# A change to a kernel

A Trainium2 kernel in raw Bass. Each change is traced through the code before it is run; then its result is given, and at the end why.

## The inputs

From the reference program:

~~~python
kernel_name = 'mk_adaln_ffn_d2_seqx_r8_5d6784'
~~~

The reference program's inputs, by name, type and shape:

~~~text
x: float32 [128, 32, 512]
cond_128: float32 [128, 128]
fside_S_0: float32 [32]
L0_cond_W0: float32 [128, 128]
L0_cond_b0: float32 [128]
L0_cond_W1: float32 [128, 128]
L0_cond_b1: float32 [128]
L0_cond_W2: float32 [128, 8]
L0_cond_b2: float32 [8]
L0_cond_weight: float32 [8, 32, 32, 1]
L0_cond_bias_k: float32 [8, 32]
L0_ffn_W_up: float32 [512, 512]
L0_ffn_gate_w: float32 [4, 512]
L0_ffn_expert_bias: float32 [4]
L0_ffn_lora_A: float32 [4, 8, 512]
L0_ffn_lora_B: float32 [4, 512, 8]
L1_cond_weight: float32 [32, 8, 9]
L1_cond_c_weight: float32 [32, 128]
L1_ffn_W_base: float32 [512, 512]
L1_ffn_b_base: float32 [512]
L1_ffn_W_gate: float32 [8, 512]
L1_ffn_A: float32 [8, 16, 512]
L1_ffn_B: float32 [8, 512, 16]
~~~

## The kernel

This version passes the check below. Parts that the changes do not touch are left out, as marked.

~~~python
from contextlib import ExitStack
import concourse.bass as bass
from concourse import mybir
ALU = mybir.AluOpType
ACT = mybir.ActivationFunctionType
AX_X = mybir.AxisListType.X
F32 = mybir.dt.float32
F32R = mybir.dt.float32r
U32 = mybir.dt.uint32
P = 128
B = 128
C = 32
H = 512
SPT = P // C
NT = B // SPT
NQ = 4
NM = H // NQ
KC = H // P
E0, R0 = 4, 8
Z0 = E0 * R0
E1, R1 = 8, 16
KATT = 8
TAPS = 9
GROUPS = 4
GC = C // GROUPS
SLOTS = TAPS + NQ - 1
PAD = NM + 2
HALF = H // 2
L0W = H + Z0 + E0
L1W = HALF + P + E1
XQ = 16 * SPT
EARLY = 4 * P
REST = 3
LOWEST = -3.4028234663852886e38
def adaln_ffn(nc, x, cond, fside, W0, b0, W1, b1, W2, b2, wmix, bias_k, w_up, gate_w,
# ... lines 36 to 38 left out
    rows_dram = nc.dram_tensor("agg_rows", [B * C], F32, kind="Internal").ap()
    with ExitStack() as ctx:
        def sb(name, shape, dt=F32):
            return ctx.enter_context(nc.sbuf_tensor(name, shape, dt))
        def sem(name):
            return ctx.enter_context(nc.semaphore(name))
        def bank(name, banks=1):
            return ctx.enter_context(nc.psum_tensor(name, [P, banks, 512], F32))
        ps_mix, ps_conv, ps_turn, ps_ct = (bank(n) for n in ("ps_mix", "ps_conv", "ps_turn", "ps_ct"))
        ps_up, ps_base = bank("ps_up", 2), bank("ps_base", 2)
# ... lines 49 to 54 left out
        wup_raw, wbase_raw = sb("wup_raw", [P, NQ, H]), sb("wbase_raw", [P, KC, H])
        ga_raw, a1_raw, g1_raw = sb("ga_raw", [Z0 + E0, H]), sb("a1_raw", [P, H]), sb("g1_raw", [E1, H])
        lb_raw, b1m_raw = sb("lb_raw", [P, E0, NQ, R0]), sb("b1m_raw", [P, E1, NQ, R1])
        ident = sb("ident", [P, P])
# ... lines 59 to 70 left out
        biasT = sb("biasT", [P, B])
        att_b = sb("att_b", [P, NT, KATT])
        wmix_t = sb("wmix_t", [P, C, KATT])
        rows = sb("rows", [P, B * C])
        up_hi, up_lo = sb("up_hi", [P, KC, L0W], F32R), sb("up_lo", [P, KC, L0W], F32R)
        base_hi = sb("base_hi", [P, NQ, 2, L1W], F32R)
        base_lo = sb("base_lo", [P, NQ, 2, L1W], F32R)
        lb_w, lb_tmp = sb("lb_w", [3 * Z0, H], F32R), sb("lb_tmp", [3 * Z0, H], F32R)
        b1_hi, b1_lo = sb("b1_hi", [P, H], F32R), sb("b1_lo", [P, H], F32R)
        taps = sb("taps", [C, GROUPS, GC, TAPS + 2 * (NQ - 1)])
        taps_q = sb("taps_q", [C, SLOTS, C, NQ])
        conv_hi, conv_lo = sb("conv_hi", [P, SLOTS, C], F32R), sb("conv_lo", [P, SLOTS, C], F32R)
        wmix_rep = sb("wmix_rep", [C, KATT, SPT, C])
        lane_rep = sb("lane_rep", [P, SPT, C])
        lb_rep = sb("lb_rep", [P, NQ, 3, E0, R0])
        b1m_t = sb("b1m_t", [P, NQ, E1, R1])
# ... lines 87 to 92 left out
        zT = sb("zT", [3 * Z0, P], F32R)
        x1p = sb("x1p", [P, NQ, NM])
        x1b = sb("x1b", [P, 2, H])
        xq = sb("xq", [P, SPT, PAD])
        xq_hi, xq_lo = sb("xq_hi", [P, SPT, PAD], F32R), sb("xq_lo", [P, SPT, PAD], F32R)
        c32, c_hi, c_lo = sb("c32", [P, SPT, NM]), sb("c_hi", [P, NQ, P], F32R), sb("c_lo", [P, NQ, P], F32R)
# ... lines 99 to 101 left out
        hw = sb("hw", [P, E1, R1])
        hT_hi, hT_lo = sb("hT_hi", [P, P], F32R), sb("hT_lo", [P, P], F32R)
        ot = sb("ot", [P, 2, H])
        in_cond, in_mlp = sem("in_cond"), [sem(f"in_mlp{n}") for n in range(3)]
        in_mix, in_bias, in_ctx, in_conv = sem("in_mix"), sem("in_bias"), sem("in_ctx"), sem("in_conv")
        in_rows, in_b1 = sem("in_rows"), sem("in_b1")
        in_up, in_base = [sem("in_up0"), sem("in_up1")], sem("in_base")
        in_small0, in_a1, in_fside, in_gate = sem("in_small0"), sem("in_a1"), sem("in_fside"), sem("in_gate")
        x_in = [sem("x_in0"), sem("x_in1")]
        rows_out, rows_in = sem("rows_out"), [sem("rows_in0"), sem("rows_in_rest")]
        xq_in, stored = sem("xq_in"), [sem("stored0"), sem("stored1")]
        ident_zero, ident_ready, consts_ready = sem("ident_zero"), sem("ident_ready"), sem("consts_ready")
        wctx_turned, wctx_copied, table_loaded = sem("wctx_turned"), sem("wctx_copied"), sem("table_loaded")
# ... lines 115 to 121 left out
        aggb_ready, ctx_ready, attb_ready = sem("aggb_ready"), sem("ctx_ready"), sem("attb_ready")
        wmix_turned, wmix_ready, conv_turned, conv_ready = (sem("wmix_turned"), sem("wmix_ready"),
                                                            sem("conv_turned"), sem("conv_ready"))
        convhi_ready = sem("convhi_ready")
        wmix_copied, lane_copied, lb_copied, b1_copied = (sem("wmix_copied"), sem("lane_copied"),
                                                          sem("lb_copied"), sem("b1_copied"))
        fill_done, fill_hi, fill_lo = sem("fill_done"), sem("fill_hi"), sem("fill_lo")
        prod_done, gsum_done, mixw_done = sem("prod_done"), sem("gsum_done"), sem("mixw_done")
        mix_done, y32_done, yhi_done, ylo_done = sem("mix_done"), sem("y32_done"), sem("yhi_done"), sem("ylo_done")
        up_done, gate0_step, z_ready, zt_done, zT_ready = (sem("up_done"), sem("gate0_step"), sem("z_ready"),
                                                           sem("zt_done"), sem("zT_ready"))
        upgate_done, basegate_done = sem("upgate_done"), sem("basegate_done")
        lb_done, x1_done, x1b_done = sem("lb_done"), sem("x1_done"), sem("x1b_done")
        xqhi_done, xqlo_done, ct_done = sem("xqhi_done"), sem("xqlo_done"), sem("ct_done")
        conv_done, c32_done, chi_done, clo_done = sem("conv_done"), sem("c32_done"), sem("chi_done"), sem("clo_done")
        base_done, gate1_step, m81_ready, e2_ready, hw_done = (sem("base_done"), sem("gate1_step"), sem("m81_ready"),
                                                               sem("e2_ready"), sem("hw_done"))
        zhi_done, slots_ready = sem("zhi_done"), sem("slots_ready")
        ht_done, hthi_done, htlo_done = sem("ht_done"), sem("hthi_done"), sem("htlo_done")
        delta_done, out_done = sem("delta_done"), sem("out_done")
        fills = []
# ... lines 143 to 145 left out
                          up_hi[:, :, cols], up_lo[:, :, cols]))
        ga = [ga_raw[:, k * P:(k + 1) * P] for k in range(KC)]
        fills.append(((in_small0, 48), ga, KC, Z0 + E0, up_hi[:, :, H:L0W], up_lo[:, :, H:L0W]))
        LB_FILL = len(fills)
        fills.append(((lb_copied, 1), [lb_rep[:, q].rearrange("m a e r -> m (a e r)")
                                        for q in range(NQ)], NQ, NM, None, None))
        fills.append(((in_gate, 16), [g1_raw[:, q:H:NQ] for q in range(NQ)], NQ, E1,
                      base_hi[:, :, 0, HALF + P:L1W], base_lo[:, :, 0, HALF + P:L1W]))
        for q in range(NQ):
            fills.append(((in_base, 32), [wbase_raw[:, dc, q:H:NQ] for dc in range(KC)], KC, P,
                          base_hi[:, q, :, 0:HALF].rearrange("m j (k d) -> m j k d", k=2),
                          base_lo[:, q, :, 0:HALF].rearrange("m j (k d) -> m j k d", k=2)))
        fills.append(((in_a1, 16), [a1_raw[:, q:H:NQ] for q in range(NQ)], NQ, P,
                      base_hi[:, :, 0, HALF:HALF + P], base_lo[:, :, 0, HALF:HALF + P]))
        fills.append(((b1_copied, 1), [b1m_t[:, q].rearrange("m e r -> m (e r)") for q in range(NQ)], NQ, NM,
                      b1_hi[:].rearrange("p (m q) -> p q m", q=NQ), b1_lo[:].rearrange("p (m q) -> p q m", q=NQ)))
        NF = len(fills)
        NF0 = LB_FILL + 1
        NF1, NF2 = NF0 + 1, NF0 + 1 + NQ
        bank_of = [ps_up[:, 0], ps_up[:, 1], ps_base[:, 0], ps_base[:, 1], ps_ct[:, 0], ps_turn[:, 0],
                   ps_mix[:, 0, SLOTS * C:], ps_base[:, 0], ps_base[:, 1], ps_ct[:, 0], ps_conv[:, 0],
                   ps_base[:, 0], ps_base[:, 1]]
        bank_free = [None, None, None, None, (wmix_ready, 1), None,
                     (y32_done, 1), (fill_lo, 3), (fill_lo, 4), (fill_lo, 5), (ctx_ready, 1),
                     (fill_lo, 8), (fill_lo, 9)]
        assert len(bank_of) == len(bank_free) == NF
        def fill_bank(n, parts=P):
            _, _, cnt, width, hi, _ = fills[n]
            v = bank_of[n][0:parts, 0:cnt * width].rearrange("p (k d) -> p k d", k=cnt)
            if hi is not None and len(hi.shape) == 4:
                v = v.rearrange("p (j k) d -> p j k d", j=2)
            return v
        def once(tile):
            return not isinstance(tile, int) or 0 <= tile < NT
        def after(eng, sem, count):
            if not isinstance(count, int) or count > 0:
                eng.wait_ge(sem, count)
        FIRST, LAST = 4, NT - 2
        STEPS = NT + 2
        def iterate(eng, body):
            for i in range(FIRST):
                body(i, i % 2)
            with eng.Fori(FIRST // 2, LAST // 2) as pair:
                body(pair * 2, 0)
                body(pair * 2 + 1, 1)
            for i in range(LAST, STEPS):
                body(i, i % 2)
        def pair_count(i, par, off):
            return (i + (off - (par + off) % 2)) * 8 + 16
        def position_major(c):
            return c[:].rearrange("m p (b o) -> m b p o", b=SPT)
        block = ctx.enter_context(nc.Block())
        @block.sync
        def _(sp):
            def load_x(t, par):
                sp.dma_start(xt[:, par], x_rows[bass.ds(t * P, P), :]).then_inc(x_in[par], 16)
            def load_base(half):
                k2 = slice(half * KC // 2, (half + 1) * KC // 2)
                sp.dma_start(wbase_raw[:, k2], w_base.rearrange("(k p) h -> p k h", p=P)[:, k2])\
                    .then_inc(in_base, 16)
            sp.dma_start(cond_s[:], cond).then_inc(in_cond, 16)
            sp.dma_start(W0_s[:], W0).then_inc(in_mlp[0], 16)
            sp.dma_start(b0_s[:], b0.rearrange("(p a) -> p a", a=1)).then_inc(in_mlp[0], 16)
            sp.dma_start(W1_s[:], W1).then_inc(in_mlp[1], 16)
            sp.dma_start(b1_s[:], b1.rearrange("(p a) -> p a", a=1)).then_inc(in_mlp[1], 16)
            sp.dma_start(W2_s[:], W2).then_inc(in_mlp[2], 16)
            sp.dma_start(b2_s[:], b2.partition_broadcast(P)).then_inc(in_mlp[2], 16)
            sp.dma_start(biask_s[:], bias_k).then_inc(in_bias, 16)
            sp.dma_start(wmix_s[:], wmix.rearrange("k o i a -> o k (i a)")).then_inc(in_mix, 16)
            for half in range(2):
                q2 = slice(half * NQ // 2, (half + 1) * NQ // 2)
                sp.dma_start(wup_raw[:, q2], w_up.rearrange("(m q) h -> m q h", q=NQ)[:, q2])\
                    .then_inc(in_up[half], 16)
                if half == 0:
                    load_x(0, 0)
# ... lines 221 to 230 left out
            for q in range(NQ):
                sp.dma_start(fside_s[q * C:(q + 1) * C], fside.rearrange("(o a) -> o a", a=1))\
                    .then_inc(in_fside, 16)
            sp.dma_start(a1_raw[:], a1.rearrange("e r d -> (e r) d")).then_inc(in_a1, 16)
            sp.dma_start(bbase_s[:], b_base.partition_broadcast(P)).then_inc(in_rows, 16)
            def body(i, par):
                if once(i):
                    sp.wait_ge(x1_done, i + 1)
                    after(sp, xqlo_done, i)
                    for b in range(SPT):
                        sp.dma_start(xq[:, b, 1:1 + NM], x1p[b * C:(b + 1) * C]).then_inc(xq_in, 16)
                    if not isinstance(i, int) or i + 2 < NT:
                        load_x(i + 2, par)
                if isinstance(i, int) and i < REST:
                    part = (B * C - EARLY) // REST
                    cols = slice(EARLY + i * part, B * C if i == REST - 1 else EARLY + (i + 1) * part)
                    sp.dma_start(rows[:, cols], rows_dram[cols].partition_broadcast(P)).then_inc(rows_in[1], 16)
                if once(i - 2):
                    sp.wait_ge(out_done, i - 1)
                    sp.dma_start(out_rows[bass.ds((i - 2) * P, P), :], ot[:, par]).then_inc(stored[par], 16)
            iterate(sp, body)
            for par in range(2):
                sp.wait_ge(stored[par], 16 * (NT // 2))
        @block.gpsimd
        def _(pool):
            pool.memset(ident[:], 0.0).then_inc(ident_zero, 1)
            pool.wait_ge(ident_zero, 1)
            pool.affine_select(out=ident[:], in_=ident[:], compare_op=ALU.not_equal, fill=1.0, base=0,
                               pattern=[[-1, P]], channel_multiplier=1).then_inc(ident_ready, 1)
            pool.dma_start(ga_raw[0:Z0], lora_a.rearrange("e r h -> (e r) h")).then_inc(in_small0, 16)
            pool.dma_start(ga_raw[Z0:Z0 + E0], gate_w).then_inc(in_small0, 16)
            pool.dma_start(lb_raw[:].rearrange("m e q r -> m e (q r)"),
                           lora_b.rearrange("e (m q) r -> m e (q r)", q=NQ)).then_inc(in_small0, 16)
# ... lines 264 to 269 left out
            def make_prod(t):
                after(pool, gsum_done, t * 2)
                pool.tensor_tensor(prod[:], wmix_t[:], att_b[:, bass.ds(t, 1), :].to_broadcast([P, C, KATT]),
                                   ALU.mult).then_inc(prod_done, 1)
# ... lines 274 to 277 left out
            pool.wait_ge(attb_ready, 1)
            pool.wait_ge(wmix_ready, 1)
            make_prod(0)
            make_prod(1)
            pool.dma_start(b1m_raw[:].rearrange("m e q r -> m e (q r)"),
                           bb1.rearrange("e (m q) r -> m e (q r)", q=NQ)).then_inc(in_b1, 16)
            pool.wait_ge(y32_done, 1)
            pool.wait_ge(yhi_done, 1)
            pool.tensor_tensor(y_lo[:], y32[:], y_hi[:], ALU.subtract).then_inc(ylo_done, 1)
            pool.wait_ge(in_b1, 16)
            pool.tensor_copy(b1m_t[:], b1m_raw[:].rearrange("m e q r -> m q e r")).then_inc(b1_copied, 1)
            def body(i, par):
                if once(i - 1):
                    pool.wait_ge(xqhi_done, i)
                    pool.wait_ge(xq_in, i * XQ)
                    pool.tensor_tensor(xq_lo[:], xq[:], xq_hi[:], ALU.subtract).then_inc(xqlo_done, 1)
                if once(i + 2):
                    make_prod(i + 2)
                if once(i + 1):
                    pool.wait_ge(y32_done, i + 2)
                    pool.wait_ge(yhi_done, i + 2)
                    pool.tensor_tensor(y_lo[:], y32[:], y_hi[:], ALU.subtract).then_inc(ylo_done, 1)
                if isinstance(i, int) and i == 0:
                    pool.wait_ge(in_rows, 32)
                if once(i):
                    pool.wait_ge(x1_done, i + 1)
                    after(pool, out_done, i - 1)
                    pool.tensor_tensor(x1b[:, par].rearrange("p (m q) -> p m q", q=NQ),
                                       x1p[:].rearrange("p q m -> p m q"),
                                       bbase_s[:].rearrange("p (m q) -> p m q", q=NQ),
                                       ALU.add).then_inc(x1b_done, 1)
            iterate(pool, body)
        @block.scalar
        def _(act):
            act.wait_ge(ident_ready, 1)
            act.activation(h1T[:, 0:1], ident[:, 0:1], ACT.Gelu).then_inc(table_loaded, 1)
            act.wait_ge(in_mlp[0], 32)
            act.wait_ge(mlp_done, 1)
            act.wait_ge(table_loaded, 1)
            act.activation(h1T[:], ps_mix[:, 0, 0:P], ACT.Gelu, bias=b0_s[:, 0:1]).then_inc(gelu_done, 1)
            act.wait_ge(in_mlp[1], 32)
            act.wait_ge(mlp_done, 2)
            act.activation(h2T[:], ps_mix[:, 0, 0:P], ACT.Gelu, bias=b1_s[:, 0:1]).then_inc(gelu_done, 1)
            act.activation(ex[:, 0:1], ident[:, 0:1], ACT.Exp).then_inc(table_loaded, 1)
            def high_part(n):
                act.wait_ge(fill_done, n + 1)
                if n == LB_FILL:
                    v = fill_bank(n, 3 * Z0)
                    act.activation(lb_w[0:2 * Z0].rearrange("p (k d) -> p k d", k=NQ), v[0:2 * Z0],
                                   ACT.Copy).then_inc(fill_hi, 1)
                    act.activation(lb_tmp[2 * Z0:].rearrange("p (k d) -> p k d", k=NQ), v[2 * Z0:],
                                   ACT.Copy).then_inc(fill_hi, 1)
                else:
                    act.activation(fills[n][4], fill_bank(n), ACT.Copy).then_inc(fill_hi, 1)
            def y_high(t):
                act.wait_ge(y32_done, t + 1)
                act.activation(y_hi[:], y32[:], ACT.Copy).then_inc(yhi_done, 1)
            act.wait_ge(att_step, 3)
            act.wait_ge(table_loaded, 2)
            act.activation(ex[:], lg[:], ACT.Exp, bias=negm[:, 0:1], accum_out=exsum[:, 0:1]).then_inc(exp_done, 1)
            act.wait_ge(taps_ready, 1)
            for q in range(NQ):
# ... lines 340 to 343 left out
                high_part(n)
            y_high(0)
            high_part(LB_FILL)
            act.wait_ge(conv_turned, 1)
            act.activation(conv_hi[:], ps_mix[:, 0, 0:SLOTS * C].rearrange("p (s o) -> p s o", s=SLOTS),
                           ACT.Copy).then_inc(convhi_ready, 1)
            high_part(NF0)
            def body(i, par):
                if once(i - 2):
                    act.wait_ge(m81_ready, i - 1)
                    act.activation(e2[:], m81[:, 0:1], ACT.Exp, bias=m81[:, 1:2], scale=-1.0).then_inc(e2_ready, 1)
                if once(i - 1):
                    if isinstance(i, int) and i == 1:
                        act.wait_ge(consts_ready, 3)
                    act.wait_ge(xq_in, i * XQ)
                    after(act, conv_done, i - 1)
                    act.activation(xq_hi[:], xq[:], ACT.Copy).then_inc(xqhi_done, 1)
                if once(i - 2):
                    act.wait_ge(ht_done, i - 1)
                    act.activation(hT_hi[:], ps_turn[:, 0, 0:P], ACT.Copy).then_inc(hthi_done, 1)
                if isinstance(i, int) and i == 0:
                    high_part(NF1)
                    high_part(NF1 + 1)
                if once(i):
                    act.wait_ge(zt_done, i + 1)
                    act.activation(zT[:], ps_turn[0:3 * Z0, 0, 0:P], ACT.Copy).then_inc(zhi_done, 1)
                if isinstance(i, int) and i == 0:
                    for n in range(NF1 + 2, NF2):
                        high_part(n)
                if once(i - 1):
                    act.wait_ge(ct_done, i)
                    for half in range(2):
                        q2 = slice(half * NQ // 2, (half + 1) * NQ // 2)
                        act.activation(position_major(c_hi)[:, :, q2],
                                       ps_ct[:, 0].rearrange("m (b p o) -> m b p o", b=SPT, p=NQ)[:, :, q2],
                                       ACT.Copy).then_inc(chi_done, 1)
                if once(i + 1):
                    y_high(i + 1)
                if isinstance(i, int) and i == 0:
                    for n in range(NF2, NF):
                        high_part(n)
            iterate(act, body)
        @block.vector
        def _(dve):
# ... lines 388 to 398 left out
            def low_part(n):
                dve.wait_ge(fill_hi, n + 1 + (n >= LB_FILL))
                if n == LB_FILL:
                    dve.tensor_tensor(lb_w[2 * Z0:].rearrange("p (k d) -> p k d", k=NQ),
                                      fill_bank(n, 3 * Z0)[2 * Z0:],
                                      lb_tmp[2 * Z0:].rearrange("p (k d) -> p k d", k=NQ),
                                      ALU.subtract).then_inc(fill_lo, 1)
                else:
                    dve.tensor_tensor(fills[n][5], fill_bank(n), fills[n][4], ALU.subtract).then_inc(fill_lo, 1)
            def mix_sums(t, half):
                if half == 0:
                    dve.wait_ge(prod_done, t + 1)
                o2 = slice(half * C // 2, (half + 1) * C // 2)
                dve.tensor_reduce(gsum[:, o2], prod[:, o2], AX_X, ALU.add).then_inc(gsum_done, 1)
            def mix_blocks(t, half):
                if half == 0:
                    dve.wait_ge(gsum_done, t * 2 + 2)
                    after(dve, mix_done, t)
                b2 = slice(half * SPT // 2, (half + 1) * SPT // 2)
                dve.tensor_tensor(mix_w[:, b2], gsum[:].unsqueeze(1).to_broadcast([P, SPT // 2, C]),
                                  quad[:, b2].unsqueeze(2).to_broadcast([P, SPT // 2, C]), ALU.mult)\
                    .then_inc(mixw_done, 1)
            def y_sum(t):
                if isinstance(t, int) and t == EARLY // P:
                    dve.wait_ge(rows_in[1], 16 * REST)
                dve.wait_ge(mix_done, t + 1)
                after(dve, ylo_done, t)
                dve.tensor_tensor(y32[:], ps_mix[:, 0].rearrange("p (k r) -> p k r", k=KC),
                                  rows[:, bass.ds(t * P, P)].unsqueeze(1).to_broadcast([P, KC, P]),
                                  ALU.add).then_inc(y32_done, 1)
# ... lines 429 to 460 left out
            dve.wait_ge(aggb_done, 1)
            dve.tensor_copy(agg_b[:], ps_mix[:, 0, 0:C]).then_inc(aggb_ready, 1)
            dve.wait_ge(wmix_turned, 1)
            dve.tensor_copy(wmix_t[:], ps_ct[:, 0, 0:KATT * C].rearrange("p (k o) -> p o k", k=KATT))\
# ... lines 465 to 473 left out
            low_part(1)
            dve.wait_ge(wctx_turned, 1)
            dve.tensor_copy(wctxT[:], ps_conv[:, 0, 0:C].unsqueeze(1).to_broadcast([P, NQ, C])).then_inc(wctx_copied, 1)
            low_part(2)
            dve.wait_ge(rows_in[0], 16)
            y_sum(0)
            for n in range(3, NF0):
                low_part(n)
            dve.wait_ge(ctx_done, 1)
            dve.wait_ge(in_fside, 64)
            dve.tensor_scalar(biasT[:], ps_conv[:, 0, 0:B], fside_s[:, 0:1], None, ALU.add).then_inc(ctx_ready, 1)
            dve.wait_ge(convhi_ready, 1)
            dve.wait_ge(fill_hi, NF0 + 2)
            dve.tensor_tensor(conv_lo[:], ps_mix[:, 0, 0:SLOTS * C].rearrange("p (s o) -> p s o", s=SLOTS),
                              conv_hi[:], ALU.subtract).then_inc(conv_ready, 1)
            low_part(NF0)
            dve.wait_ge(in_rows, 32)
            def turned_low(t):
                dve.wait_ge(hthi_done, t + 1)
                dve.tensor_tensor(hT_lo[:], ps_turn[:, 0, 0:P], hT_hi[:], ALU.subtract).then_inc(htlo_done, 1)
            def x1_sum(t, par):
                dve.wait_ge(lb_done, t + 1)
                after(dve, xq_in, t * XQ)
                after(dve, x1b_done, t)
                dve.tensor_tensor(x1p[:].rearrange("p (j q) m -> p j q m", j=2),
                                  ps_up[:, :, 0:HALF].rearrange("p j (q m) -> p j q m", q=2),
                                  xt[:, par].rearrange("p (m j q) -> p j q m", j=2, q=2), ALU.add)\
                    .then_inc(x1_done, 1)
            def z_low(t):
                dve.wait_ge(zhi_done, t + 1)
                dve.tensor_tensor(zT[Z0:2 * Z0], ps_turn[Z0:2 * Z0, 0, 0:P], zT[Z0:2 * Z0], ALU.subtract)\
                    .then_inc(zT_ready, 1)
            G1 = 5
            G0 = 3
            slots = ps_base[:, 0, L1W:L1W + E1]
            def body(i, par):
                if once(i - 2):
                    t = i - 2
                    logits = ps_base[:, 0, HALF + P:L1W]
# ... lines 513 to 520 left out
                    dve.wait_ge(e2_ready, t + 1)
                    dve.tensor_scalar(den[:], e2[:], 1.0, None, ALU.add).then_inc(gate1_step, 1)
                    dve.wait_ge(gate1_step, t * G1 + 1)
                    dve.scalar_tensor_tensor(r1[:], slots, ix1[:, 1:2], e2[:].to_broadcast([P, E1]),
# ... lines 525 to 562 left out
                if once(i):
                    z_low(i)
                final = isinstance(i, int) and i == NT - 1
                if final:
                    x1_sum(i, par)
                if once(i - 1):
                    dve.wait_ge(conv_done, i)
                    after(dve, ct_done, i - 1)
                    for half in range(2):
                        b2 = slice(half * SPT // 2, (half + 1) * SPT // 2)
                        dve.tensor_tensor(c32[:, b2], ps_conv[:, 0].rearrange("p (b m) -> p b m", b=SPT)[:, b2],
                                          biasT[:, bass.ds((i - 1) * SPT + half * (SPT // 2), SPT // 2)].unsqueeze(2)
                                          .to_broadcast([P, SPT // 2, NM]), ALU.add).then_inc(c32_done, 1)
                if once(i - 2):
                    dve.wait_ge(delta_done, i - 1)
                    dve.wait_ge(x1b_done, i - 1)
                    after(dve, stored[par], pair_count(i, par, -4))
                    dve.tensor_tensor(ot[:, par].rearrange("p (j d) -> p j d", j=2), ps_base[:, :, 0:HALF],
                                      x1b[:, par].rearrange("p (j d) -> p j d", j=2), ALU.add)\
                        .then_inc(out_done, 1)
                if once(i) and not final:
                    x1_sum(i, par)
                if once(i - 1):
                    dve.wait_ge(chi_done, i * 2)
                    dve.tensor_tensor(position_major(c_lo),
                                      ps_ct[:, 0].rearrange("m (b p o) -> m b p o", b=SPT, p=NQ),
                                      position_major(c_hi), ALU.subtract).then_inc(clo_done, 1)
                if once(i + 1):
                    y_sum(i + 1)
                if isinstance(i, int) and i == 0:
                    for n in range(NF1 + 2, NF):
                        low_part(n)
                    dve.wait_ge(consts_ready, 1)
                    dve.wait_ge(fill_lo, NF)
                    dve.tensor_copy(slots, iota8[:]).then_inc(slots_ready, 1)
            iterate(dve, body)
        @block.tensor
        def _(pe):
            pe.wait_ge(ident_ready, 1)
            def fill(n):
                load, blocks, cnt, width, _, _ = fills[n]
                pe.wait_ge(*load)
                if bank_free[n]:
                    pe.wait_ge(*bank_free[n])
                for k, src in enumerate(blocks):
                    rows_in_, cols = src.shape[0], width
                    outp = 3 * Z0 if n == LB_FILL else P
                    mm = pe.transpose(bank_of[n][0:outp, k * cols:(k + 1) * cols], src,
                                      ident[0:rows_in_, 0:rows_in_])
                mm.then_inc(fill_done, 1)
# ... lines 613 to 638 left out
            def turn_hw(t):
                pe.wait_ge(hw_done, t + 1)
                pe.wait_ge(zT_ready, t + 2 if once(t + 1) else NT)
                pe.transpose(ps_turn[:, 0, 0:P], hw[:].rearrange("p e r -> p (e r)"), ident[:])\
                    .then_inc(ht_done, 1)
            def turn_z(t):
                pe.wait_ge(z_ready, t + 1)
                after(pe, htlo_done, t - 1)
                after(pe, zT_ready, t)
                pe.transpose(ps_turn[0:3 * Z0, 0, 0:P],
                             zm[:].rearrange("p a z -> p (a z)"),
                             ident[:]).then_inc(zt_done, 1)
            def lora_delta(t):
                pe.wait_ge(zT_ready, t + 1)
                for j in range(2):
                    mm = pe.matmul(ps_up[:, j, 0:HALF], zT[:], lb_w[:, j * HALF:(j + 1) * HALF],
                                   start=False, stop=True, skip_group_check=True)
                mm.then_inc(lb_done, 1)
            def mix(t, par):
                pe.wait_ge(x_in[par], pair_of_x(t, par))
                pe.wait_ge(mixw_done, (t + 1) * 2)
                if isinstance(t, int) and t == 1:
                    pe.wait_ge(conv_ready, 1)
                    pe.wait_ge(fill_lo, NF1)
                for k in range(KC):
                    mm = pe.matmul(ps_mix[:, 0, k * P:(k + 1) * P], xt[:, par, k * P:(k + 1) * P],
                                   mix_w[:].rearrange("p b o -> p (b o)"), start=True, stop=True)
                mm.then_inc(mix_done, 1)
            def pair_of_x(t, par):
                return (t - par) * 8 + 16
            fill(0)
            fill(1)
            pe.wait_ge(in_ctx, 16)
            pe.wait_ge(attb_ready, 1)
            pe.transpose(ps_conv[:, 0, 0:C], wctx_s[:], ident[0:C, 0:C]).then_inc(wctx_turned, 1)
            fill(2)
            pe.wait_ge(aggb_ready, 1)
            mix(0, 0)
            pe.wait_ge(wctx_copied, 1)
            pe.matmul(ps_conv[:, 0, 0:B], wctxT[:].rearrange("c p o -> c (p o)"), condT[:], start=True, stop=True)\
                .then_inc(ctx_done, 1)
            for n in range(3, NF1):
                fill(n)
            pe.wait_ge(taps_ready, 1 + NQ)
            for s in range(SLOTS):
                mm = pe.transpose(ps_mix[:, 0, s * C:(s + 1) * C],
                                  taps_q[:, SLOTS - 1 - s].rearrange("o c q -> o (c q)"), ident[0:C, 0:C])
            mm.then_inc(conv_turned, 1)
            pe.wait_ge(fill_lo, LB_FILL)
            def body(i, par):
                if once(i):
                    pe.wait_ge(yhi_done, i + 1)
                    after(pe, x1_done, i)
                    for j, cols, done in ((1, slice(HALF, L0W), upgate_done), (0, slice(0, HALF), up_done)):
# ... lines 693 to 699 left out
                        for k in range(KC):
                            mm = pe.matmul(into, y_lo[:, k], up_hi[:, k, cols], start=False,
                                           stop=(k == KC - 1), skip_group_check=True)
                        mm.then_inc(done, 1)
                if isinstance(i, int) and i == 0:
                    for n in range(NF1, NF2):
                        fill(n)
                    pe.wait_ge(fill_lo, NF0)
                if isinstance(i, int) and i == 1:
                    pe.wait_ge(consts_ready, 3)
                    pe.wait_ge(fill_lo, NF)
                    pe.wait_ge(slots_ready, 1)
                final = isinstance(i, int) and i == NT - 1
                last = isinstance(i, int) and i >= NT
                if once(i - 2) and not last:
                    turn_hw(i - 2)
                if once(i - 1):
                    pe.wait_ge(xqhi_done, i)
                    after(pe, c32_done, (i - 1) * 2)
                    for part, (rhs, weights) in enumerate(((xq_hi, (conv_hi, conv_lo)), (xq_lo, (conv_hi,)))):
                        if part == 1:
                            if last:
                                turn_hw(i - 2)
                            if final:
                                lora_delta(i)
# ... lines 725 to 727 left out
                        for w in weights:
# ... lines 729 to 734 left out
                            if final and part == 0 and w is conv_hi:
                                turn_z(i)
                    mm.then_inc(conv_done, 1)
                elif last:
                    turn_hw(i - 2)
                if once(i) and not once(i - 1):
                    turn_z(i)
                if once(i - 2):
                    pe.wait_ge(hthi_done, i - 1)
                    for n, (lhs, w) in enumerate(((hT_hi, b1_hi), (hT_hi, b1_lo), (hT_lo, b1_hi))):
                        if n == 2:
                            pe.wait_ge(htlo_done, i - 1)
                        for j in range(2):
                            mm = pe.matmul(ps_base[:, j, 0:HALF], lhs[:], w[:, j * HALF:(j + 1) * HALF],
                                           start=False, stop=(n == 2), skip_group_check=True)
                    mm.then_inc(delta_done, 1)
                if once(i) and not final:
                    lora_delta(i)
                if once(i - 1):
                    after(pe, clo_done, i - 1)
                    for b in range(SPT):
                        if b % (SPT // 2) == 0:
                            pe.wait_ge(c32_done, (i - 1) * 2 + 1 + b // (SPT // 2))
                        mm = pe.transpose(ps_ct[:, 0, b * P:(b + 1) * P], c32[:, b], ident[:])
                    mm.then_inc(ct_done, 1)
                if once(i + 1):
                    mix(i + 1, 1 - par)
                if isinstance(i, int) and i == 0:
                    for n in range(NF2, NF):
                        fill(n)
                if once(i - 1):
                    after(pe, out_done, i - 1)
                    for j, width, done in ((0, L1W, basegate_done), (1, HALF, base_done)):
                        for q in range(NQ):
                            if j == 0 and q % (NQ // 2) == 0:
                                pe.wait_ge(chi_done, (i - 1) * 2 + 1 + q // (NQ // 2))
                            for w in (base_hi, base_lo):
                                pe.matmul(ps_base[:, j, 0:width], c_hi[:, q], w[:, q, j, 0:width],
                                          start=(q == 0 and w is base_hi), stop=False, skip_group_check=True)
                        if j == 0:
                            pe.wait_ge(clo_done, i)
                        for q in range(NQ):
                            mm = pe.matmul(ps_base[:, j, 0:width], c_lo[:, q], base_hi[:, q, j, 0:width],
                                           start=False, stop=(q == NQ - 1), skip_group_check=True)
                        mm.then_inc(done, 1)
            iterate(pe, body)
_INS = ['x', 'cond_128', 'fside_S_0', 'L0_cond_W0', 'L0_cond_b0', 'L0_cond_W1', 'L0_cond_b1', 'L0_cond_W2',
# ... lines 782 to 784 left out
def kernel(**inputs):
# ... lines 786 to 791 left out
    for name in _INS:
        a = _np.ascontiguousarray(inputs[name])
        arrays[f"in_{name}"] = a
        args.append(nc.dram_tensor(f"in_{name}", a.shape, _mybir.dt.from_np(a.dtype), kind="ExternalInput").ap())
    out = nc.dram_tensor("out_x", (B, C, H), F32, kind="ExternalOutput")
# ... lines 797 to 799 left out
~~~

## The check

Each version is built for the chip and then run in the instruction-level simulator with its race detector on. The run must end, and the outputs must be finite and agree with the reference within bounds. A version can fail by a data race, a semaphore race, a deadlock, NaN or inf, wrong values, a read of memory that it has not written, or a refusal by the build. The simulator fills memory that was never written with NaN and refuses most reads of bytes that still belong to an earlier tile.

## Change 1, to the kernel above

~~~diff
--- before.py
+++ after.py
@@ -77,6 +77,7 @@
         base_lo = sb("base_lo", [P, NQ, 2, L1W], F32R)
         lb_w, lb_tmp = sb("lb_w", [3 * Z0, H], F32R), sb("lb_tmp", [3 * Z0, H], F32R)
         b1_hi, b1_lo = sb("b1_hi", [P, H], F32R), sb("b1_lo", [P, H], F32R)
+        base_p, a1_p, g1_p = sb("base_p", [P, KC, H]), sb("a1_p", [P, H]), sb("g1_p", [E1, H])
         taps = sb("taps", [C, GROUPS, GC, TAPS + 2 * (NQ - 1)])
         taps_q = sb("taps_q", [C, SLOTS, C, NQ])
         conv_hi, conv_lo = sb("conv_hi", [P, SLOTS, C], F32R), sb("conv_lo", [P, SLOTS, C], F32R)
@@ -126,6 +127,7 @@
         wmix_copied, lane_copied, lb_copied, b1_copied = (sem("wmix_copied"), sem("lane_copied"),
                                                           sem("lb_copied"), sem("b1_copied"))
         fill_done, fill_hi, fill_lo = sem("fill_done"), sem("fill_hi"), sem("fill_lo")
+        basep_ready, a1p_ready, g1p_ready = sem("basep_ready"), sem("a1p_ready"), sem("g1p_ready")
         prod_done, gsum_done, mixw_done = sem("prod_done"), sem("gsum_done"), sem("mixw_done")
         mix_done, y32_done, yhi_done, ylo_done = sem("mix_done"), sem("y32_done"), sem("yhi_done"), sem("ylo_done")
         up_done, gate0_step, z_ready, zt_done, zT_ready = (sem("up_done"), sem("gate0_step"), sem("z_ready"),
@@ -149,25 +151,26 @@
         LB_FILL = len(fills)
         fills.append(((lb_copied, 1), [lb_rep[:, q].rearrange("m a e r -> m (a e r)")
                                         for q in range(NQ)], NQ, NM, None, None))
-        fills.append(((in_gate, 16), [g1_raw[:, q:H:NQ] for q in range(NQ)], NQ, E1,
-                      base_hi[:, :, 0, HALF + P:L1W], base_lo[:, :, 0, HALF + P:L1W]))
-        for q in range(NQ):
-            fills.append(((in_base, 32), [wbase_raw[:, dc, q:H:NQ] for dc in range(KC)], KC, P,
-                          base_hi[:, q, :, 0:HALF].rearrange("m j (k d) -> m j k d", k=2),
-                          base_lo[:, q, :, 0:HALF].rearrange("m j (k d) -> m j k d", k=2)))
-        fills.append(((in_a1, 16), [a1_raw[:, q:H:NQ] for q in range(NQ)], NQ, P,
+        for k in range(KC):
+            cols = slice(k * P, (k + 1) * P)
+            fills.append(((basep_ready, KC), [base_p[:, dc, cols] for dc in range(KC)], KC, P,
+                          base_hi[:, k, :, 0:HALF].rearrange("m j (k d) -> m j k d", k=2),
+                          base_lo[:, k, :, 0:HALF].rearrange("m j (k d) -> m j k d", k=2)))
+        fills.append(((a1p_ready, 1), [a1_p[:, k * P:(k + 1) * P] for k in range(KC)], KC, P,
                       base_hi[:, :, 0, HALF:HALF + P], base_lo[:, :, 0, HALF:HALF + P]))
         fills.append(((b1_copied, 1), [b1m_t[:, q].rearrange("m e r -> m (e r)") for q in range(NQ)], NQ, NM,
                       b1_hi[:].rearrange("p (m q) -> p q m", q=NQ), b1_lo[:].rearrange("p (m q) -> p q m", q=NQ)))
+        fills.append(((g1p_ready, 1), [g1_p[:, k * P:(k + 1) * P] for k in range(KC)], KC, E1,
+                      base_hi[:, :, 0, HALF + P:L1W], base_lo[:, :, 0, HALF + P:L1W]))
         NF = len(fills)
-        NF0 = LB_FILL + 1
-        NF1, NF2 = NF0 + 1, NF0 + 1 + NQ
+        NF1 = LB_FILL + 1
+        NF2 = NF1 + KC
         bank_of = [ps_up[:, 0], ps_up[:, 1], ps_base[:, 0], ps_base[:, 1], ps_ct[:, 0], ps_turn[:, 0],
-                   ps_mix[:, 0, SLOTS * C:], ps_base[:, 0], ps_base[:, 1], ps_ct[:, 0], ps_conv[:, 0],
-                   ps_base[:, 0], ps_base[:, 1]]
+                   ps_base[:, 0], ps_base[:, 1], ps_ct[:, 0], ps_conv[:, 0],
+                   ps_base[:, 0], ps_base[:, 1], ps_ct[:, 0]]
         bank_free = [None, None, None, None, (wmix_ready, 1), None,
-                     (y32_done, 1), (fill_lo, 3), (fill_lo, 4), (fill_lo, 5), (ctx_ready, 1),
-                     (fill_lo, 8), (fill_lo, 9)]
+                     (fill_lo, 3), (fill_lo, 4), (fill_lo, 5), (ctx_ready, 1),
+                     (fill_lo, 7), (fill_lo, 8), (fill_lo, 9)]
         assert len(bank_of) == len(bank_free) == NF
         def fill_bank(n, parts=P):
             _, _, cnt, width, hi, _ = fills[n]
@@ -246,7 +249,7 @@
                     cols = slice(EARLY + i * part, B * C if i == REST - 1 else EARLY + (i + 1) * part)
                     sp.dma_start(rows[:, cols], rows_dram[cols].partition_broadcast(P)).then_inc(rows_in[1], 16)
                 if once(i - 2):
-                    sp.wait_ge(out_done, i - 1)
+                    sp.wait_ge(out_done, (i - 1) * 2)
                     sp.dma_start(out_rows[bass.ds((i - 2) * P, P), :], ot[:, par]).then_inc(stored[par], 16)
             iterate(sp, body)
             for par in range(2):
@@ -281,9 +284,23 @@
             make_prod(1)
             pool.dma_start(b1m_raw[:].rearrange("m e q r -> m e (q r)"),
                            bb1.rearrange("e (m q) r -> m e (q r)", q=NQ)).then_inc(in_b1, 16)
+            def chunk_rows(w):
+                return w.rearrange("d (k m q) -> d k q m", k=KC, q=NQ)
+            def by_chunk(w):
+                return w.rearrange("d (k q m) -> d k q m", k=KC, q=NQ)
+            pool.wait_ge(in_base, 16)
+            for dc in range(KC // 2):
+                pool.tensor_copy(by_chunk(base_p[:, dc]), chunk_rows(wbase_raw[:, dc])).then_inc(basep_ready, 1)
             pool.wait_ge(y32_done, 1)
             pool.wait_ge(yhi_done, 1)
             pool.tensor_tensor(y_lo[:], y32[:], y_hi[:], ALU.subtract).then_inc(ylo_done, 1)
+            pool.wait_ge(in_base, 32)
+            for dc in range(KC // 2, KC):
+                pool.tensor_copy(by_chunk(base_p[:, dc]), chunk_rows(wbase_raw[:, dc])).then_inc(basep_ready, 1)
+            pool.wait_ge(in_a1, 16)
+            pool.tensor_copy(by_chunk(a1_p[:]), chunk_rows(a1_raw[:])).then_inc(a1p_ready, 1)
+            pool.wait_ge(in_gate, 16)
+            pool.tensor_copy(by_chunk(g1_p[:]), chunk_rows(g1_raw[:])).then_inc(g1p_ready, 1)
             pool.wait_ge(in_b1, 16)
             pool.tensor_copy(b1m_t[:], b1m_raw[:].rearrange("m e q r -> m q e r")).then_inc(b1_copied, 1)
             def body(i, par):
@@ -301,7 +318,7 @@
                     pool.wait_ge(in_rows, 32)
                 if once(i):
                     pool.wait_ge(x1_done, i + 1)
-                    after(pool, out_done, i - 1)
+                    after(pool, out_done, (i - 1) * 2)
                     pool.tensor_tensor(x1b[:, par].rearrange("p (m q) -> p m q", q=NQ),
                                        x1p[:].rearrange("p q m -> p m q"),
                                        bbase_s[:].rearrange("p (m q) -> p m q", q=NQ),
@@ -347,7 +364,6 @@
             act.wait_ge(conv_turned, 1)
             act.activation(conv_hi[:], ps_mix[:, 0, 0:SLOTS * C].rearrange("p (s o) -> p s o", s=SLOTS),
                            ACT.Copy).then_inc(convhi_ready, 1)
-            high_part(NF0)
             def body(i, par):
                 if once(i - 2):
                     act.wait_ge(m81_ready, i - 1)
@@ -361,6 +377,12 @@
                 if once(i - 2):
                     act.wait_ge(ht_done, i - 1)
                     act.activation(hT_hi[:], ps_turn[:, 0, 0:P], ACT.Copy).then_inc(hthi_done, 1)
+                if once(i - 1):
+                    act.wait_ge(conv_done, i)
+                    after(act, ct_done, (i - 1) * 2)
+                    for b in range(SPT):
+                        act.activation(c32[:, b], ps_conv[:, 0, b * NM:(b + 1) * NM], ACT.Identity,
+                                       bias=biasT[:, bass.ds((i - 1) * SPT + b, 1)]).then_inc(c32_done, 1)
                 if isinstance(i, int) and i == 0:
                     high_part(NF1)
                     high_part(NF1 + 1)
@@ -371,7 +393,7 @@
                     for n in range(NF1 + 2, NF2):
                         high_part(n)
                 if once(i - 1):
-                    act.wait_ge(ct_done, i)
+                    act.wait_ge(ct_done, i * 2)
                     for half in range(2):
                         q2 = slice(half * NQ // 2, (half + 1) * NQ // 2)
                         act.activation(position_major(c_hi)[:, :, q2],
@@ -477,16 +499,14 @@
             low_part(2)
             dve.wait_ge(rows_in[0], 16)
             y_sum(0)
-            for n in range(3, NF0):
+            for n in range(3, NF1):
                 low_part(n)
             dve.wait_ge(ctx_done, 1)
             dve.wait_ge(in_fside, 64)
             dve.tensor_scalar(biasT[:], ps_conv[:, 0, 0:B], fside_s[:, 0:1], None, ALU.add).then_inc(ctx_ready, 1)
             dve.wait_ge(convhi_ready, 1)
-            dve.wait_ge(fill_hi, NF0 + 2)
             dve.tensor_tensor(conv_lo[:], ps_mix[:, 0, 0:SLOTS * C].rearrange("p (s o) -> p s o", s=SLOTS),
                               conv_hi[:], ALU.subtract).then_inc(conv_ready, 1)
-            low_part(NF0)
             dve.wait_ge(in_rows, 32)
             def turned_low(t):
                 dve.wait_ge(hthi_done, t + 1)
@@ -503,6 +523,20 @@
                 dve.wait_ge(zhi_done, t + 1)
                 dve.tensor_tensor(zT[Z0:2 * Z0], ps_turn[Z0:2 * Z0, 0, 0:P], zT[Z0:2 * Z0], ALU.subtract)\
                     .then_inc(zT_ready, 1)
+            def turn_c(t):
+                after(dve, clo_done, t)
+                for half in range(2):
+                    dve.wait_ge(c32_done, t * SPT + (half + 1) * (SPT // 2))
+                    dve.transpose(ps_ct[:, 0, half * HALF:(half + 1) * HALF],
+                                  c32[:, half * (SPT // 2):(half + 1) * (SPT // 2)].rearrange("p b m -> p (b m)"))\
+                        .then_inc(ct_done, 1)
+            def out_sum(i, par, j):
+                if j == 0:
+                    dve.wait_ge(delta_done, i - 1)
+                    dve.wait_ge(x1b_done, i - 1)
+                    after(dve, stored[par], pair_count(i, par, -4))
+                dve.tensor_tensor(ot[:, par, j * HALF:(j + 1) * HALF], ps_base[:, j, 0:HALF],
+                                  x1b[:, par, j * HALF:(j + 1) * HALF], ALU.add).then_inc(out_done, 1)
             G1 = 5
             G0 = 3
             slots = ps_base[:, 0, L1W:L1W + E1]
@@ -566,20 +600,10 @@
                 if final:
                     x1_sum(i, par)
                 if once(i - 1):
-                    dve.wait_ge(conv_done, i)
-                    after(dve, ct_done, i - 1)
-                    for half in range(2):
-                        b2 = slice(half * SPT // 2, (half + 1) * SPT // 2)
-                        dve.tensor_tensor(c32[:, b2], ps_conv[:, 0].rearrange("p (b m) -> p b m", b=SPT)[:, b2],
-                                          biasT[:, bass.ds((i - 1) * SPT + half * (SPT // 2), SPT // 2)].unsqueeze(2)
-                                          .to_broadcast([P, SPT // 2, NM]), ALU.add).then_inc(c32_done, 1)
+                    turn_c(i - 1)
                 if once(i - 2):
-                    dve.wait_ge(delta_done, i - 1)
-                    dve.wait_ge(x1b_done, i - 1)
-                    after(dve, stored[par], pair_count(i, par, -4))
-                    dve.tensor_tensor(ot[:, par].rearrange("p (j d) -> p j d", j=2), ps_base[:, :, 0:HALF],
-                                      x1b[:, par].rearrange("p (j d) -> p j d", j=2), ALU.add)\
-                        .then_inc(out_done, 1)
+                    out_sum(i, par, 0)
+                    out_sum(i, par, 1)
                 if once(i) and not final:
                     x1_sum(i, par)
                 if once(i - 1):
@@ -659,7 +683,6 @@
                 pe.wait_ge(mixw_done, (t + 1) * 2)
                 if isinstance(t, int) and t == 1:
                     pe.wait_ge(conv_ready, 1)
-                    pe.wait_ge(fill_lo, NF1)
                 for k in range(KC):
                     mm = pe.matmul(ps_mix[:, 0, k * P:(k + 1) * P], xt[:, par, k * P:(k + 1) * P],
                                    mix_w[:].rearrange("p b o -> p (b o)"), start=True, stop=True)
@@ -704,7 +727,7 @@
                 if isinstance(i, int) and i == 0:
                     for n in range(NF1, NF2):
                         fill(n)
-                    pe.wait_ge(fill_lo, NF0)
+                    pe.wait_ge(fill_lo, NF1)
                 if isinstance(i, int) and i == 1:
                     pe.wait_ge(consts_ready, 3)
                     pe.wait_ge(fill_lo, NF)
@@ -715,7 +738,7 @@
                     turn_hw(i - 2)
                 if once(i - 1):
                     pe.wait_ge(xqhi_done, i)
-                    after(pe, c32_done, (i - 1) * 2)
+                    after(pe, c32_done, (i - 1) * SPT)
                     for part, (rhs, weights) in enumerate(((xq_hi, (conv_hi, conv_lo)), (xq_lo, (conv_hi,)))):
                         if part == 1:
                             if last:
@@ -750,21 +773,14 @@
                     mm.then_inc(delta_done, 1)
                 if once(i) and not final:
                     lora_delta(i)
-                if once(i - 1):
-                    after(pe, clo_done, i - 1)
-                    for b in range(SPT):
-                        if b % (SPT // 2) == 0:
-                            pe.wait_ge(c32_done, (i - 1) * 2 + 1 + b // (SPT // 2))
-                        mm = pe.transpose(ps_ct[:, 0, b * P:(b + 1) * P], c32[:, b], ident[:])
-                    mm.then_inc(ct_done, 1)
                 if once(i + 1):
                     mix(i + 1, 1 - par)
                 if isinstance(i, int) and i == 0:
                     for n in range(NF2, NF):
                         fill(n)
                 if once(i - 1):
-                    after(pe, out_done, i - 1)
                     for j, width, done in ((0, L1W, basegate_done), (1, HALF, base_done)):
+                        after(pe, out_done, (i - 2) * 2 + 1 + j)
                         for q in range(NQ):
                             if j == 0 and q % (NQ // 2) == 0:
                                 pe.wait_ge(chi_done, (i - 1) * 2 + 1 + q // (NQ // 2))
~~~

### Trace

1. Hunks, in order.
- New SBUF `base_p`, `a1_p`, `g1_p`; new semaphores `basep_ready`, `a1p_ready`, `g1p_ready`.
- Fill list: base, a1 and g1 read the permuted copies; g1 moves to the end; `bank_of` and `bank_free` are rewritten.
- `out_done` counts two per tile in sync and pool.
- Pool gains ten copies.
- Scalar loses `high_part(NF0)`, gains four Identity activations per tile into `c32`, and counts `ct_done` by two.
- Vector loses the wait `fill_hi, NF0 + 2`, `low_part(NF0)` and the `c32` sums, and gains `turn_c` and `out_sum`.
- Tensor loses `fill_lo, NF1` in `mix(1)` and the `c32` transposes; the counts of `c32_done` and `out_done` change.

2. Fill numbers. Four up fills are 0-3, ga is 4, and `LB_FILL` = 5. Formerly g1 was 6, base 7-10, a1 11, b1 12. Now NF1 = 6, base is 6-9, NF2 = 10, a1 10, b1 11, g1 12, NF = 13. Both lists hold 13 entries. Fill 6 reuses fill 2's bank and waits `fill_lo` 3; 7 reuses 3's, 4; 8 reuses 4's, 5; 9 waits `ctx_ready`; 10, 11, 12 reuse the banks of 6, 7, 8 and wait 7, 8, 9. Each count equals the prior user's index plus one, so these reuses are covered.

3. Layout. The Trainium skill's VectorE page says that the DVE transpose does independent 32x32 blocks. Input partition is 32q+o and column is b*128+32k+m. Output partition is therefore 32q+m and column b*128+32k+o. Position k*128+4m+q is expected at partition 32q+m of chunk k. `by_chunk` puts column k*128+32q+m in `base_p`, and the PE transpose of chunk k lands it on partition 32q+m. The a1 and g1 copies follow the same map. The permutation agrees. The output is fp32, 4 bytes, in PSUM, which VectorE may write. Whether the builder takes a [128, 256] transpose into PSUM is not stated by the skill.

4. Does the tap transpose still wait for the bank `ps_mix`? Before, PE ran `for n in range(3, NF1): fill(n)` with n = 3..6, and fill 6 had `bank_free` equal to `(y32_done, 1)`. Only after it did PE write `ps_mix[:, 0, s * C:(s + 1) * C]` for 12 slots, columns 0-383. Now the loop is n = 3, 4, 5. Their waits are the `in_up` load with None, `in_small0` 48 with `(wmix_ready, 1)`, and `lb_copied` 1 with None. Then comes `pe.wait_ge(taps_ready, 1 + NQ)`.

5. Could one of those semaphores imply `y32_done` 1? `y_sum(0)` on vector waits `rows_in[0]` and `mix_done` 1, and reads all 512 columns of `ps_mix`. `wmix_ready` comes from a vector copy printed ahead of `low_part(1)`, hence before `y_sum(0)`. The scalar `taps_ready` loop stands before `y_high(0)`, whose wait is scalar's first printed one on `y32_done`. The increment of `lb_copied` is not printed; pool's printed wait on `y32_done` comes after `make_prod(1)`, past pool's left-out setup lines. Vector's printed lines after `y_sum(0)` raise neither. The other waits of PE between `mix(0)` and the taps are `wctx_copied` (vector, before `y_sum(0)`) and fill loads.

6. Thus PE's tap transposes overwrite columns 0-383 of the bank while vector's read of mix result 0 is ordered by nothing printed. PE queue order says nothing about VectorE. By the skill's PSUM page, a TensorE write and a VectorE read on the same bank and quadrant must be kept apart by a semaphore. Here the bytes themselves are shared. The removed `(y32_done, 1)` was the edge. This is a data race in the preamble, before any loop trip.

7. Does `mix(1)` lose anything by dropping `fill_lo, NF1`? No fill lives in `ps_mix` now, and `conv_ready` covers the tap reads. The removed `fill_hi, NF0 + 2` kept scalar's g1 read apart from vector's `conv_lo` read; that read is gone and `convhi_ready` orders `conv_hi`. Both are sound.

8. Counts per tile. i = 1: PE waits on `out_done` -1 and 0 are skipped. i = 2: 1 then 2, which match halves 0 and 1 of tile 0. i = 10: 17 and 18, tile 8's halves. Sync at i = 2 waits 2, and at i = 33 waits 64. `c32_done` reaches 4 per tile; `turn_c(t)` waits 4t+2 and 4t+4. `ct_done` is 2 per tile, and scalar's rewrite of `c32` waits (i-1)*2. `turn_c` rewrites `ps_ct` after `clo_done` t, which follows `chi_done`. At t = 0 the `fill_lo, NF` wait on vector covers fill 12's reads. `biasT` is complete by fill 9's `ctx_ready`, and PE's later `conv_done` carries that order to scalar.

9. Scalar's new place in the cycle. In body i it now waits `conv_done, i` before `zT`. In a middle trip, i = 10, PE finishes its convolution and then needs `lora_delta(10)`, so no loop closes. NT = 32, so `final` is i = 31. There PE, at part 1 and before `mm.then_inc(conv_done, 1)`, calls `lora_delta(31)`, which waits `zT_ready` 32.

10. `zT_ready` 32 comes from `z_low(31)`, which waits `zhi_done` 32. Scalar raises that only in body 31 after `act.wait_ge(conv_done, 31)`. Convolutions of i = 1..30 give 30. The 31st increment stands behind `lora_delta(31)`. PE, scalar and vector wait on each other for ever. The left-out lines 725-734 lie inside the part loop and cannot move the printed increment.

11. Two faults are found. The hang is certain but is reached only at i = 31, near the end of the run. The unordered PE write over `ps_mix` lies in the preamble, on every schedule, since no printed semaphore links `y_sum(0)` to the tap transposes. A race detector that stops at the access meets it first; if it reports only after the run, the hang would show instead. The forecast is a data race on `ps_mix`, with deadlock the close alternative.

Verdict before the run: it fails with a data race (chance of passing: 2 in 100).

### Result

The version failed with a semaphore race.

~~~text
SemaphoreRace: Pool (I-226) waits for semaphore $112 in_base >= 16, which can be met by SP (I-65) (incremented it to 16) and also by SP (I-68) (incremented it to 32): on hardware the wait may pass after either.
~~~

## Trying a fix

Both calls of `load_base` add 16 to `in_base`: SP I-65 to 16, I-68 to 32. Pool I-226 waits for 16, then reads `wbase_raw[:, 0:2]`. DMA completions are unordered across engines, so a count of 16 does not identify the half. The change set this off; the fills waited for 32. The repair must identify each half. One semaphore per half, as `in_up` has, keeps the early copies; waiting for 32 first would give them up. No other printed wait takes part of a DMA count this way. The patch also mends two faults from the trace: step 6, by `y32_done` 1 before the tap transposes, and step 10, by moving the `c32` activations behind the `zT` one. Only `in_base` is what the message names.

~~~diff
--- before.py
+++ after.py
@@ -107,5 +107,5 @@
         in_mix, in_bias, in_ctx, in_conv = sem("in_mix"), sem("in_bias"), sem("in_ctx"), sem("in_conv")
         in_rows, in_b1 = sem("in_rows"), sem("in_b1")
-        in_up, in_base = [sem("in_up0"), sem("in_up1")], sem("in_base")
+        in_up, in_base = [sem("in_up0"), sem("in_up1")], [sem("in_base0"), sem("in_base1")]
         in_small0, in_a1, in_fside, in_gate = sem("in_small0"), sem("in_a1"), sem("in_fside"), sem("in_gate")
         x_in = [sem("x_in0"), sem("x_in1")]
@@ -206,5 +206,5 @@
                 k2 = slice(half * KC // 2, (half + 1) * KC // 2)
                 sp.dma_start(wbase_raw[:, k2], w_base.rearrange("(k p) h -> p k h", p=P)[:, k2])\
-                    .then_inc(in_base, 16)
+                    .then_inc(in_base[half], 16)
             sp.dma_start(cond_s[:], cond).then_inc(in_cond, 16)
             sp.dma_start(W0_s[:], W0).then_inc(in_mlp[0], 16)
@@ -289,5 +289,5 @@
             def by_chunk(w):
                 return w.rearrange("d (k q m) -> d k q m", k=KC, q=NQ)
-            pool.wait_ge(in_base, 16)
+            pool.wait_ge(in_base[0], 16)
             for dc in range(KC // 2):
                 pool.tensor_copy(by_chunk(base_p[:, dc]), chunk_rows(wbase_raw[:, dc])).then_inc(basep_ready, 1)
@@ -295,5 +295,5 @@
             pool.wait_ge(yhi_done, 1)
             pool.tensor_tensor(y_lo[:], y32[:], y_hi[:], ALU.subtract).then_inc(ylo_done, 1)
-            pool.wait_ge(in_base, 32)
+            pool.wait_ge(in_base[1], 16)
             for dc in range(KC // 2, KC):
                 pool.tensor_copy(by_chunk(base_p[:, dc]), chunk_rows(wbase_raw[:, dc])).then_inc(basep_ready, 1)
@@ -378,10 +378,4 @@
                     act.wait_ge(ht_done, i - 1)
                     act.activation(hT_hi[:], ps_turn[:, 0, 0:P], ACT.Copy).then_inc(hthi_done, 1)
-                if once(i - 1):
-                    act.wait_ge(conv_done, i)
-                    after(act, ct_done, (i - 1) * 2)
-                    for b in range(SPT):
-                        act.activation(c32[:, b], ps_conv[:, 0, b * NM:(b + 1) * NM], ACT.Identity,
-                                       bias=biasT[:, bass.ds((i - 1) * SPT + b, 1)]).then_inc(c32_done, 1)
                 if isinstance(i, int) and i == 0:
                     high_part(NF1)
@@ -394,4 +388,9 @@
                         high_part(n)
                 if once(i - 1):
+                    act.wait_ge(conv_done, i)
+                    after(act, ct_done, (i - 1) * 2)
+                    for b in range(SPT):
+                        act.activation(c32[:, b], ps_conv[:, 0, b * NM:(b + 1) * NM], ACT.Identity,
+                                       bias=biasT[:, bass.ds((i - 1) * SPT + b, 1)]).then_inc(c32_done, 1)
                     act.wait_ge(ct_done, i * 2)
                     for half in range(2):
@@ -704,4 +703,5 @@
                 fill(n)
             pe.wait_ge(taps_ready, 1 + NQ)
+            pe.wait_ge(y32_done, 1)
             for s in range(SLOTS):
                 mm = pe.transpose(ps_mix[:, 0, s * C:(s + 1) * C],
~~~

Each wait on `in_base` now has a single possible increment. The tap transposes follow vector's read of mix 0, and in body 31 `zhi_done` no longer waits for the convolution, so `lora_delta(31)` can proceed. The patch adds one semaphore and assumes that no left-out line names `in_base`. The main risks are a further fault hidden in the left-out vector lines and the layout of the vector transpose. A pass is more likely than not. Chance of passing: 72 in 100.

The patched version passed the check.

The pass confirms that each wait on `in_base[0]` and `in_base[1]` can be met by one increment; the patched version was not run on a chip. The patch cures the fault and keeps the early copies. It gives up only the early place of the `c32` activations, now behind `zT`. "Both calls of `load_base`" rests on left-out lines. No run tested the `y32_done` wait or the `c32` move alone.

## Why change 1 failed

By the Trainium skill's DMA page, completion is not FIFO per issuing engine, and with two DMAs in flight on one semaphore, increments of the later one can fill the count. Before the change the fills waited `(in_base, 32)`, the full total, which only both complete transfers give. A chip could be harmed: Pool may copy stale rows into `base_p`, as that page reports stale reads from a shared semaphore on trn2 (not run for this kernel).

The trace in hindsight. No step visited `pool.wait_ge(in_base, 16)`. Step 1 passed over it with "Pool gains ten copies"; the diff adds six (two and two for base, one a1, one g1). The new `basep_ready` fills were checked for layout, but not the wait that feeds their copies. It was left unasked which DMA can meet 16. The printed `.then_inc(in_base, 16)` inside `load_base(half)`, beside the old `(in_base, 32)`, pointed to two increments on one semaphore and a wait at the intermediate value.

Steps 4 to 6 and 9 to 10 name two further faults, neither shown by a run: the first stopped at the semaphore race, and the patched version mends both. The first is likely real, as no printed semaphore orders the read before the tap transposes. The second follows from the printed code: `lora_delta(31)` needs `zT_ready` 32 while scalar waits `conv_done` 31. Step 11 ranked only these two.

To carry over. When a change makes a consumer wait for part of a total that several DMAs raise on one semaphore, check which DMAs can meet that count. While the transfers are not ordered, a partial count does not say which has landed; the full total, or one semaphore per transfer, does. A partial count is safe where every increment that it does not count is ordered after the wait, or after the increments that it counts.
